# A change to a kernel

A Trainium2 kernel in raw Bass. Each change is traced through the code before it is run; then its result is given, and at the end why.

## The inputs

From the reference program:

~~~python
kernel_name = 'mk_seq_postln_d1_jaxref_r8_20e676'
_drawn_inputs = setup_inputs
def setup_inputs(seed: int=0):
    np.random.seed(seed)
    _w = jnp.asarray
    def _L0_attn_setup():
        import jax, jax.numpy as jnp
        import numpy as np
        N_HEAD = 32
        ROPE_BASE = 10000.0
        def _rope_cos_sin(T, n_elem, dtype):
            theta = 1.0 / ROPE_BASE ** (jnp.arange(0, n_elem, 2, dtype=dtype) / n_elem)
            seq_idx = jnp.arange(T, dtype=dtype)
            idx_theta = jnp.outer(seq_idx, theta)
            idx_theta2 = jnp.concatenate([idx_theta, idx_theta], axis=-1)
            return (jnp.cos(idx_theta2), jnp.sin(idx_theta2))
        def _apply_rope(x, cos, sin):
            d2 = x.shape[-1] // 2
            rot = jnp.concatenate([-x[..., d2:], x[..., :d2]], axis=-1)
            return x * cos + rot * sin
        key = jax.random.key(seed)
        k1, k2, k3, k4 = jax.random.split(key, 4)
        B, T, C = (1, 256, 512)
        s_in = 1.0 / np.sqrt(C)
        return {'x': jax.random.normal(k1, (B, T, C), jnp.float32), 'w_attn': jax.random.normal(k2, (3 * C, C), jnp.float32) * s_in, 'w_proj': jax.random.normal(k3, (C, C), jnp.float32) * s_in, 'adapter_wte': jax.random.normal(k4, (10, C), jnp.float32), 'gating': jnp.ones((1,), jnp.float32)}
    _L0_attn_in = _L0_attn_setup()
    def _L0_ffn_setup():
        import jax, jax.numpy as jnp
        import numpy as np
        TOP_K = 2
        SCALING = 32.0 / 64.0
        key = jax.random.key(seed)
        ks = jax.random.split(key, 6)
        Bsz, S, Din, Dout, R, E = (4, 256, 512, 512, 64, 16)
        x = jax.random.normal(ks[0], (Bsz, S, Din), dtype=jnp.float32)
        base_w = jax.random.normal(ks[1], (Dout, Din), dtype=jnp.float32) * 0.02
        base_b = jax.random.normal(ks[2], (Dout,), dtype=jnp.float32) * 0.02
        A = jax.random.normal(ks[3], (R, Din), dtype=jnp.float32) * (1.0 / np.sqrt(Din))
        B = jax.random.normal(ks[4], (E, Dout, R), dtype=jnp.float32) * 0.02
        router_w = jax.random.normal(ks[5], (E, Din), dtype=jnp.float32) * 0.02
        return {'x': x, 'base_w': base_w, 'base_b': base_b, 'A': A, 'B': B, 'router_w': router_w}
    _L0_ffn_in = _L0_ffn_setup()
    _d = {'L0_attn_x': _L0_attn_in['x'], 'L0_attn_w_attn': _L0_attn_in['w_attn'], 'L0_attn_w_proj': _L0_attn_in['w_proj'], 'L0_attn_adapter_wte': _L0_attn_in['adapter_wte'], 'L0_attn_gating': _L0_attn_in['gating'], 'L0_ffn_base_w': _L0_ffn_in['base_w'], 'L0_ffn_base_b': _L0_ffn_in['base_b'], 'L0_ffn_A': _L0_ffn_in['A'], 'L0_ffn_B': _L0_ffn_in['B'], 'L0_ffn_router_w': _L0_ffn_in['router_w']}
    _x0 = _d['L0_attn_x']
    _d['L0_attn_x'] = jax.random.normal(jax.random.fold_in(jax.random.key(seed), 1), (2, 1024, 512), dtype=_x0.dtype)
    del _x0
    return _d
def setup_inputs(seed=0):
    import zlib
    import numpy as np
    out = dict(_drawn_inputs(seed))
    spreads = {}
    factors = {'L0_ffn_base_b': 3.179}
    for name, (base, spread) in spreads.items():
        noise = np.random.default_rng([zlib.crc32(name.encode()), seed]).standard_normal(out[name].shape)
        drawn = base * np.exp(spread * noise) if base else spread * noise
        out[name] = jnp.asarray(drawn.astype(out[name].dtype))
    for name, factor in factors.items():
        out[name] = (out[name] * factor).astype(out[name].dtype)
    return out
~~~

## The kernel

This version passes the check below. Parts that the changes do not touch are left out, as marked.

~~~python
from contextlib import ExitStack
import concourse.bass as bass
from concourse import mybir
F32 = mybir.dt.float32
F32R = mybir.dt.float32r
I32 = mybir.dt.int32
ALU = mybir.AluOpType
ACT = mybir.ActivationFunctionType
AX = mybir.AxisListType
NB, T, C, H = 2, 1024, 512, 32
HD = C // H
J = 10
E, R = 16, 64
P = 128
CC = C // P
TT = 512
NTT = T // TT
BANK = 512
HG = 4
GB = H // HG
G = NB * GB
QT = T // P
# ... lines 23 to 27 left out
NEG = -3.0e38
VW = 32
EPS = 1e-5
NEWTON = 3
NORM_STEPS = 4 + 3 * NEWTON
HEAD = {"y_added": 2, "unit_full": 4, "unit_read": 8, "roped": 2, "part_low": 2,
        "value_read": 2, "adapter_shifted": 2, "x_high": 2, "x_low": 2, "pst0": 16, "pst1": 16}
MAX_BANKS = [
    [(0, 0, 1), (2, 0, 3)],
    [(1, 0, 2), (5, 4, 2)],
    [(3, 0, 4)],
    [(4, 0, 4)],
    [(4, 4, 1), (6, 4, 3)],
    [(5, 0, 4)],
    [(6, 0, 4)],
    [(7, 0, 4)],
    [(7, 4, 4)],
]
NMB = len(MAX_BANKS)
# ... lines 47 to 53 stand in the diff
LEAD = 8
ROWS_LAG = 2
CHUNKS = G // 2
def width(hf, kb):
    return min(BANK, (hf + 1) * BANK - kb * P)
def whole(hf, kb):
    return [[(h, hf, kb, 0)] for h in range(HG)]
def joint(hf, kb, kb2):
    return [[(h, hf, kb, 0), (h, hf, kb2, width(hf, kb))] for h in range(HG)]
def halves(*blocks):
    return [[(h, hf, kb, 0), (h + 2, hf, kb, width(hf, kb))] for hf, kb in blocks for h in range(2)]
TILE_STEPS = [whole(0, 0), halves((0, 2), (1, 6)), joint(0, 1, 3), whole(1, 0), joint(1, 5, 7), whole(1, 1),
              whole(1, 4), whole(1, 2), whole(1, 3)]
NS = len(TILE_STEPS)
SCORE_BANKS = HG * NS
SCORE_BUFS, MAX_BUFS, PT_BUFS = 3, 4, 6
PLACE = {(hf, kb, h): (st, i, col) for st, chunks in enumerate(TILE_STEPS) for i, pieces in enumerate(chunks)
         for h, hf, kb, col in pieces}
assert all(sum(width(hf, kb) for _, hf, kb, _ in pieces) == BANK for chunks in TILE_STEPS for pieces in chunks)
VALUE_STEPS = [(0, [0]), (0, [2]), (0, [1, 3]), (1, [0]), (1, [6]), (1, [5, 7]), (1, [1]), (1, [4]), (1, [2]), (1, [3])]
NPV = len(VALUE_STEPS)
LAST_VALUE = [max(i for i, (hf, _) in enumerate(VALUE_STEPS) if hf == half_) for half_ in range(2)]
# ... lines 76 to 78 left out
def chunks_of(i):
    hf, kbs = VALUE_STEPS[i]
    return sorted({PLACE[hf, kb, h][1] for kb in kbs for h in range(HG)})
def last_chunk(i):
    return HG * tile_of(i) + chunks_of(i)[-1]
READ_UP = [1 + max(i for i in range(NPV) if tile_of(i) == st) for st in range(NS)]
LAST_OF_PT = [max(st for st in range(NS) if (NS * (G - 1) + st) % PT_BUFS == i) for i in range(PT_BUFS)]
# ... lines 86 to 92 left out
def excess(g, w):
    return g >= EXCESS_FROM and bank_of(w) == EXCESS
def joined(g, w):
    return g >= EXCESS_FROM and bank_of(w) == JOINED
# ... lines 97 to 110 left out
SLOTS = NMX + 1
def place_slots():
    first, calc_at, rows_at, slot, tiles = [], None, None, 0, 0
    for c in range(SCORE_BANKS):
        first.append(slot)
        for _ in range(MAX_AT.count(c)):
# ... lines 117 to 122 left out
    assert slot == SLOTS and tiles == NMX
    return first + [SLOTS], calc_at, rows_at
# ... lines 125 to 132 left out
for _g in range(G):
    USE0.append(USE0[-1] + sum(held(_g, n) for n in range(SLOTS)))
MAX_TOTAL = USE0[G]
def use_of(g, slot):
    return USE0[g] + sum(held(g, n) for n in range(slot))
def slots_with(kind, g):
    return [n for n in range(SLOTS) if n != ROWS_AT and held(g, n) and kind(g + max_tile(n)[0], max_tile(n)[1])]
EXCESS_USES = [use_of(_g, n) for _g in range(G) for n in slots_with(excess, _g)]
EXCESS_CHUNK = {n: EXCESS_LAG + max(c for c in range(SCORE_BANKS) if FIRST[c] <= n) for n in slots_with(excess, EXCESS_FROM)}
assert len(EXCESS_CHUNK) == HG and all(max_tile(n)[0] == 1 for n in EXCESS_CHUNK)
def reads_before(use):
    return use - sum(u < use for u in EXCESS_USES)
def excess_before(g):
    return sum(len(slots_with(excess, n)) for n in range(min(g, G)))
def joins_read(g):
    return reads_before(use_of(g, slots_with(joined, g)[-1])) + 1
def head_of(w):
    pr, par, _ = max_of(w)
    return 2 * par + pr
EXCESS_HEADS = [head_of(max_tile(n)[1]) for n in slots_with(excess, EXCESS_FROM)]
# ... lines 153 to 184 left out
SOFT_TILE = 4 * sum(SOFT_STEPS)
def soft_before(a_, part_):
    return sum(SOFT_STEPS[p_] for _, p_ in SOFT_ORDER[:SOFT_ORDER.index((a_, part_))])
# ... lines 188 to 197 left out
def build(nc, d):
    with ExitStack() as ctx:
# ... lines 200 to 203 left out
        def sb(stack, name, shape, dt=F32):
            return stack.enter_context(nc.sbuf_tensor(name, shape, dt))
        q_parts = nc.dram_tensor("q_parts", (NB * H, PARTS, HD, T), F32, kind="Internal").ap()
        dens = nc.dram_tensor("dens", (2, T // BANK, HG, BANK), F32, kind="Internal").ap()
# ... lines 208 to 210 left out
        cmask = sb(ctx, "cmask", [P, BANK])
        mx = [sb(ctx, f"mx{i}", [P, 2, HG, QT]) for i in range(3)]
        mall = sb(ctx, "mall", [P, HG * QT])
        mneg = sb(ctx, "mneg", [P, 2, 2, 2 * QT], F32R)
        mrow = [sb(ctx, f"mrow{i}", [2 * HG * QT, P], F32R) for i in range(3)]
        with ExitStack() as v:
            v_all = sb(v, "v_all", [P, G, QT, HG * HD])
        b_low = sb(ctx, "b_low", [P, 4, CC, C], F32R)
        y_all = sb(ctx, "y_all", [P, CC, NB * T])
        with ExitStack() as a:
# ... lines 221 to 227 left out
            wqh = sb(a, "wqh", [P, CC, 2 * C], F32R)
            wql = sb(a, "wql", [P, CC, 2 * C], F32R)
            wvh = sb(a, "wvh", [P, CC, C], F32R)
            wvl = sb(a, "wvl", [P, CC, C], F32R)
            xs = sb(a, "xs", [P, 2, TT])
            part = [sb(a, f"part{i}", [P, PARTS, 2, TT], F32R) for i in range(2)]
            pat = [sb(a, f"pat{i}", [80, 4, P]) for i in range(2)]
            gate = sb(a, "gate", [P, 1])
            akm = sb(a, "akm", [P, 16])
            avm = sb(a, "avm", [80, 8])
            akbd = sb(a, "akbd", [P, 2, 2, 16, J])
            avbd = sb(a, "avbd", [80, 4, P])
            asum = sb(a, "asum", [P, 4, H])
            with ExitStack() as a0:
                at_raw = sb(a0, "at_raw", [P, CC, J])
                ath = sb(a0, "ath", [P, CC, 80], F32R)
                atl = sb(a0, "atl", [P, CC, 80], F32R)
            with ExitStack() as a1:
# ... lines 246 to 251 stand in the diff
        rev = sb(bc, "rev", [P, E])
        hr = [sb(bc, f"hr{i}", [P, R]) for i in range(2)]
        ex = [sb(bc, f"ex{i}", [P, E]) for i in range(2)]
        sm = sb(bc, "sm", [P, 72])
        rt = sb(bc, "rt", [P, 6, E])
        comb = [sb(bc, f"comb{i}", [P, E]) for i in range(2)]
        arl = sb(bc, "arl", [P, CC, R + E], F32R)
        sb(bc, "spare", [P, 688 - 2 * R - 4 * E - 72 - 6 * E - CC * (R + E)])
        qs, ks = [None] * 3, [None] * 3
        for i in range(3):
            qs[i] = sb(bc, f"qs{i}", [P, 2, T], F32R)
            ks[i] = sb(bc, f"ks{i}", [P, 2, T], F32R)
        vb = [sb(bc, f"vb{i}", [P, QT, HG, VW]) for i in range(2)]
        yts = sb(bc, "yts", [P, T])
        yv = sb(bc, "yv", [P, T])
        rspread = sb(bc, "rspread", [P, T])
        den = sb(bc, "den", [P, T // 32])
        rden = sb(bc, "rden", [P, T // 32])
# ... lines 270 to 288 left out
        x1, xb = ([v_all[:].rearrange("p g q n -> p (g q n)")[:, (2 * n + i) * C:(2 * n + i + 1) * C] for i in range(2)] for n in range(2))
        wfh, wfl, wbh0 = (buf[:].rearrange("p r t -> p (r t)").rearrange("p (c n) -> p c n", c=CC)
                          for buf in (qs[1], ks[1], ks[2]))
        with ExitStack() as b:
            pt = [sb(b, f"pt{i}", [P, HG, BANK]) for i in range(PT_BUFS)]
        with ExitStack() as c:
            xth = [sb(c, f"xth{i}", [P, CC, P], F32R) for i in range(2)]
            xtl = [sb(c, f"xtl{i}", [P, CC, P], F32R) for i in range(2)]
            wbh1 = sb(c, "wbh1", [P, CC, C], F32R)
            gth, gtl = (sb(c, name, [P, 8, P], F32R) for name in ("gth", "gtl"))
            bias = sb(c, "bias", [P, C])
            gbuf = [sb(c, f"g{i}", [P, E, R]) for i in range(2)]
            outb = [sb(c, f"outb{i}", [P, C]) for i in range(2)]
        bank = [psum(f"bank{i}", 2 * 512) for i in range(4)]
        def half(i, dt=None):
            return bank[i // 2][:, 512 * (i % 2):512 * (i % 2) + 512]
        def max_out(use):
            if EARLY[1] <= use <= NMX:
                return half(LATE_BANKS[(use - EARLY[1]) % MAX_BUFS])
            return half(6 + use % 2) if use < EARLY[1] else half(SCORE_BUFS + use % MAX_BUFS)
        values_out = half(SCORE_BUFS + MAX_BUFS)
# ... lines 310 to 316 stand in the diff
            return not isinstance(value, int) or value > 0
        def apart(eng, value):
            if not isinstance(value, int):
                eng.sem_inc(S("carrier"), 1)
        def S(name):
            if name not in s:
                s[name] = sem(name)
            return s[name]
        def three(pe, out, lh, ll, rh, rl, first, last):
            pe.matmul(out, lh, rh, start=first, stop=False)
            pe.matmul(out, ll, rh, start=False, stop=False)
            return pe.matmul(out, lh, rl, start=False, stop=last)
        NU = 4
        NV = 12
        TILES = NB * NTT
        xT_d = d["xT"].rearrange("(c p) t -> p c t", p=P)
        wT_d = d["w_attnT"].rearrange("(c p) n -> p c n", p=P)
        y_flat = y_all[:].rearrange("p c t -> p (c t)")
        v_flat = v_all[:].rearrange("p g q n -> p (g q n)")
        wst = [v_flat[:, i * CC * C:(i + 1) * CC * C].rearrange("p (c n) -> p c n", c=CC) for i in range(4)]
        wbl0, wbl1 = (b_low[:, n] for n in (2, 3))
        WEIGHTS = [(wph[:], wpl[:]), (wfh, wfl), (wbh0, wbl0), (wbh1[:], wbl1)]
# ... lines 339 to 344 left out
        W_PARTS = [tuple((wv if n0 == 2 * C else wq)[:, cs_, n0 % (2 * C):n0 % (2 * C) + C] for wq, wv in ((wqh, wvh), (wql, wvl)))
# ... lines 346 to 348 left out
        def issue_group(eng, g, slot, done, picks=(0, 1)):
            for pick in picks:
                dst, src = ((qs[slot], q_parts), (ks[slot], k_parts))[pick]
                heads = src[g * HG:(g + 1) * HG].rearrange("(r a) s d t -> a s d r t", a=2)
# ... lines 353 to 358 left out
        def _(sp):
            sp.nop().then_inc(S("pst0"), HEAD["pst0"])
            sp.nop().then_inc(S("pst1"), HEAD["pst1"])
            def load_w(i):
                cs_, n0 = W_PIECES[i]
                sp.dma_start(w_raw[:, cs_, n0:n0 + C], wT_d[:, cs_, n0:n0 + C]).then_inc(S(f"w{i}_ld"), 16)
            for c_ in range(CC):
                sp.dma_start(x_quarter(c_), xT_d[:, c_, 0:TT]).then_inc(S(f"x{c_}_ld" if c_ else "x_ld"), 16)
# ... lines 367 to 376 left out
            sp.dma_start(cmask[:, BANK - P:], d["cmask"]).then_inc(S("mask_ld"), 16)
# ... lines 378 to 389 left out
            def load_group(g, picks=(0, 1)):
                if g >= 3:
                    sp.wait_ge(S("score_full"), SCORE_BANKS * (g - 2))
                issue_group(sp, g, slot_of(g), f"qk{g % 3}", picks)
# ... lines 394 to 406 left out
            for b in range(NB):
                for u in range(NTT):
# ... lines 409 to 416 left out
                    if tau + 2 == TILES:
                        load_x(*divmod(tau + 1, NTT), tau + 1, 1)
                    if not more:
                        sp.wait_ge(S("unit_full"), HEAD["unit_full"] + NU * TILES)
                        load_group(1)
                    store_unit(b, u, tau, 2)
                    if tau == TILES - 3:
                        sp.wait_ge(S("pst0"), HEAD["pst0"] + 16 * 4 * NTT * 2)
                        sp.wait_ge(S("unit_full"), HEAD["unit_full"] + NU * (tau + 1))
                        issue_group(sp, 0, 1, "qk_early")
                    if tau == TILES - 2:
                        sp.wait_ge(S("unit_full"), HEAD["unit_full"] + NU * (tau + 1))
                        load_group(0)
                        load_ones([slot_of(0)], "ones0_ld")
                    store_unit(b, u, tau, 3)
            store_max(0, NMX)
            sp.wait_ge(S("value_full"), NV * TILES)
            load_ones([slot_of(1), slot_of(2)], "ones_ld")
            for n in range(2):
                sp.wait_ge(S(f"pst{n}"), HEAD[f"pst{n}"] + 16 * 4 * TILES * 2)
            def load_weight(n, c_):
                name, k0 = CW[n]
                sp.dma_start(wst[n][:, c_], d[name].rearrange("(c p) n -> p c n", p=P)[:, k0 + c_]).then_inc(S(f"cw{n}_ld"), 16)
            def move_den(g, i):
                q0 = i * BANK
                sp.wait_ge(S("y_copied"), 2 * g + i + 1)
                if g > 0:
                    sp.wait_ge(S("den_inverted"), g)
                sp.dma_start(den[HALF * i:HALF * (i + 1)], yts[HD:P:VW, q0:q0 + BANK]).then_inc(S(f"den{i}_moved"), 16)
            def move_y(g, i):
                r0, q0 = HALF * (g % 2), i * BANK
                sp.wait_ge(S("y_copied"), 2 * g + i + 1)
                if g >= 2:
                    sp.wait_ge(S("y_added"), HEAD["y_added"] + 2 * (g // 2 - 1) + i + 1)
                for h in range(HG):
                    sp.dma_start(yv[r0 + HD * h:r0 + HD * h + HD, q0:q0 + BANK], yts[VW * h:VW * h + HD, q0:q0 + BANK]
                                 ).then_inc(S(f"y{i}_moved"), 16)
            def spread_den(g):
                r0 = HALF * (g % 2)
                sp.wait_ge(S("den_inverted"), g + 1)
                if g >= 2:
                    sp.wait_ge(S("den_spread"), 16 * HG * (g - 1))
                sp.dma_start(dens[g % 2].rearrange("i h (a b) -> (i h a) b", b=T // 32), rden[:]).then_inc(S("den_stored"), 16)
                sp.wait_ge(S("den_stored"), 16 * (g + 1))
                for h in range(HG):
                    sp.dma_start(rspread[r0 + HD * h:r0 + HD * h + HD].rearrange("p (i c) -> p i c", c=BANK), dens[g % 2, :, h].partition_broadcast(HD)
                                 ).then_inc(S("den_spread"), 16)
            def sp_group(g):
# ... lines 465 to 485 stand in the diff
                if g + 1 < G:
                    store_max(g + 1, use_of(g, ROWS_AT))
                for n, c_ in WEIGHTS_AT.get(g, []):
                    sp.wait_ge(S("max_read"), joins_read(g - 1))
                    load_weight(n, c_)
                if g == G - 2:
                    sp.dma_start(rev[:], d["rev"]).then_inc(S("rev_ld"), 16)
            x_d, o_d = d["x"], d["out"]
            def load_xin(t, m):
                if ahead(t - 1):
                    sp.wait_ge(S("x1_built"), t - 1)
                sp.dma_start(xin[m], x_d[bass.ds(t * P, P), :]).then_inc(S(f"xin{m}"), 16)
            def store_out(t, m):
                sp.wait_ge(S("out_built"), t + 1)
                sp.dma_start(o_d[bass.ds(t * P, P), :], outb[m][:]).then_inc(S(f"ost{m}"), 16)
            for g in range(G):
                sp_group(g)
            sp.wait_ge(S("pv_done"), NPV * G)
            sp.dma_start(bias[:], d["base_b"].partition_broadcast(P)).then_inc(S("bias_ld"), 16)
            move_y(G - 1, 0)
            move_den(G - 1, 1)
            move_y(G - 1, 1)
# ... lines 508 to 518 left out
        def _(gp):
# ... lines 520 to 522 left out
            def remainder(tau, j):
                gp.wait_ge(S("part_high"), 4 * tau + j + 1)
                gp.tensor_tensor(part[j % 2][:, 1], rope[j % 2][:], part[j % 2][:, 0], ALU.subtract).then_inc(S("part_low"), 1)
            def divide(k, i):
                g, n = 2 * k + 1, 2 * k + i
                q0 = i * BANK
                gp.wait_ge(S("den_spread"), 16 * HG * (g + 1))
                gp.wait_ge(S(f"y{i}_moved"), 16 * HG * (g + 1))
                gp.wait_ge(S("y_added"), HEAD["y_added"] + n)
                gp.tensor_tensor(yv[:, q0:q0 + BANK], yv[:, q0:q0 + BANK], rspread[:, q0:q0 + BANK], ALU.mult
# ... lines 533 to 535 left out
                ydst = y_all[:, k % CC, t0:t0 + BANK]
                gp.tensor_tensor(ydst, ydst, yv[:, q0:q0 + BANK], ALU.add).then_inc(S("y_added"), 1)
            def build_v(g):
                if g >= 2:
                    gp.wait_ge(S("pv_done"), NPV * (g - 1))
                gp.wait_ge(S("v_set"), 2)
                gp.tensor_copy(vb[g % 2][:, :, :, 0:HD], v_all[:, g].rearrange("p q (h e) -> p q h e", e=HD)
# ... lines 543 to 552 left out
            def split_y(t, m):
# ... lines 554 to 557 left out
                    gp.wait_ge(S("proj_full"), t - 1)
                    apart(gp, t)
                src = y_all[:, :, bass.ds(t * P, P)]
                gp.tensor_copy(yth[m], src).then_inc(S("y_high"), 1)
                gp.wait_ge(S("y_high"), t + 1)
                apart(gp, t)
                gp.tensor_tensor(ytl[m], src, yth[m], ALU.subtract).then_inc(S("y_low"), 1)
            def negate_q(g):
                gp.wait_ge(S(f"qk{(g + 1) % 3}"), 16 * LOADS * ((g + 1) // 3 + 1))
                gp.wait_ge(S("excess_copied"), excess_before(g))
                gp.wait_ge(S("diag_masked"), len(MASKED) * (g - 1) + sum(last_chunk(i) <= NEGATE_AT for i in MASKED))
                for par in range(2):
                    r0 = HALF * par
                    gp.tensor_scalar(nq[r0:r0 + KR], qs[slot_of(g + 1)][r0:r0 + KR, :, T - P:].bitcast(F32), -1.0, None, ALU.mult
                                     ).then_inc(S("q_negated"), 1)
                    gp.wait_ge(S("q_negated"), 2 * (g + 1 - EXCESS_FROM) + par + 1)
            def mask_excess(g, i):
                blk = excess_buf(g, EXCESS_HEADS[i])[:, BANK - P:]
                gp.wait_ge(S("excess_copied"), excess_before(g) + i + 1)
                gp.affine_select(out=blk, in_=blk, compare_op=ALU.is_ge, fill=0.0, base=0,
                                 pattern=[[-1, P]], channel_multiplier=1).then_inc(S("excess_masked"), 1)
            def split_proj(c_):
                gp.wait_ge(S("cw0_ld"), 16 * (c_ + 1))
                gp.tensor_copy(wph[:, c_], wst[0][:, c_]).then_inc(S("wp_high"), 1)
                gp.wait_ge(S("wp_high"), c_ + 1)
                gp.tensor_tensor(wpl[:, c_], wst[0][:, c_], wph[:, c_], ALU.subtract).then_inc(S("wp_low"), 1)
            def mask_diagonal(g, i):
                hf, kbs = VALUE_STEPS[i]
                chunks = chunks_of(i)
                buf = pt[(NS * g + tile_of(i)) % PT_BUFS][:, chunks[0]:chunks[-1] + 1]
                gp.wait_ge(S("exp_done"), g * SCORE_BANKS + last_chunk(i) + 1)
                cols = sorted({PLACE[hf, kb, h][2] for kb in kbs for h in range(HG)})
                for col in cols:
                    blk = buf[:, :, col:col + P]
                    last = gp.affine_select(out=blk, in_=blk, compare_op=ALU.is_ge, fill=0.0, base=0,
                                            pattern=[[0, len(chunks)], [1, P]], channel_multiplier=-1)
                last.then_inc(S("diag_masked"), 1)
            def gp_group(g):
                if g == G - 2:
                    split_y(0, 0)
                    split_y(1, 1)
                for c in range(SCORE_BANKS):
                    if g in SPLIT_GROUPS and c == SPLIT_AT:
                        split_proj(SPLIT_GROUPS.index(g))
                    for i, slot in enumerate(slots_with(excess, g)):
# ... lines 603 to 618 left out
            gp.wait_ge(S("pv_done"), NPV * G)
# ... lines 620 to 645 left out
        def _(act):
            act.nop().then_inc(S("value_read"), HEAD["value_read"])
            act.nop().then_inc(S("x_high"), HEAD["x_high"])
            def w_high(i):
                cs_, n0 = W_PIECES[i]
                act.wait_ge(S(f"w{i}_ld"), 16)
# ... lines 652 to 658 left out
            def x_high_first(c_):
                act.wait_ge(S(f"x{c_}_ld" if c_ else "x_ld"), 16)
# ... lines 661 to 681 left out
            for b in range(NB):
                for u in range(NTT):
                    tau = NTT * b + u
                    def v_out(a_):
                        return v_all[:, bass.ds(b * GB, GB), u * 4 + a_, :]
# ... lines 687 to 735 left out
            def evac_y(g, i):
                act.wait_ge(S("pv_done"), NPV * g + LAST_VALUE[i] + 1)
                if g > 0:
                    act.wait_ge(S(f"den{i}_moved"), 16 * g)
                    act.wait_ge(S(f"y{i}_moved"), 16 * HG * g)
                act.copy(yts[:, i * BANK:(i + 1) * BANK], values_out).then_inc(S("y_copied"), 1)
            def hi_x(t, m):
                act.wait_ge(S("x1_transposed"), t + 1)
                if isinstance(t, int) and t == 0:
                    act.wait_ge(S("pv_done"), (G - 1) * NPV + READ_UP[LAST_OF_PT[0]])
# ... lines 746 to 766 left out
            def act_group(g):
                for c in range(SCORE_BANKS):
                    st, h = divmod(c, HG)
# ... lines 770 to 777 left out
                    if c == HG and g == 0:
# ... lines 779 to 784 left out
                    if h == 0 and k >= PT_BUFS:
                        act.wait_ge(S("pv_done"), NPV * ((k - PT_BUFS) // NS) + READ_UP[(k - PT_BUFS) % NS])
# ... lines 787 to 792 left out
            act.wait_ge(S("pv_done"), NPV * G)
# ... lines 794 to 807 left out
        def _(ve):
            ve.memset(cmask[:, 0:BANK - P], 0.0).then_inc(S("mask_cleared"), 1)
# ... lines 810 to 813 left out
            def w_low(i):
                cs_, n0 = W_PIECES[i]
                ve.wait_ge(S("w_high"), i + 1)
                ve.tensor_tensor(W_PARTS[i][1], w_raw[:, cs_, n0:n0 + C], W_PARTS[i][0], ALU.subtract).then_inc(S("w_low"), 1)
            def x_low(tau, m, hf):
                ve.wait_ge(S("x_high"), HEAD["x_high"] + 2 * tau + hf + 1)
                ve.tensor_tensor(xl[m][:, 2 * hf:2 * hf + 2], xs[:],
                                 xh[m][:, 2 * hf:2 * hf + 2], ALU.subtract).then_inc(S("x_low"), 1)
            def x_low_first(c_):
# ... lines 823 to 826 left out
                ve.tensor_tensor(xl[0][:, c_], x_quarter(c_), xh[0][:, c_], ALU.subtract
# ... lines 828 to 833 left out
            ve.tensor_tensor(atl[:].rearrange("p c (h j) -> p c h j", j=J),
                             at_raw[:].unsqueeze(2).to_broadcast([P, CC, 8, J]),
                             ath[:].rearrange("p c (h j) -> p c h j", j=J), ALU.subtract).then_inc(S("adapter_low"), 1)
# ... lines 837 to 855 left out
            def rotate(tau, u, j):
                n = 4 * tau + j
                ve.wait_ge(S("unit_full"), HEAD["unit_full"] + n + 1)
                if n < 8:
                    ve.wait_ge(S(f"cs{u}_ld"), 16)
# ... lines 861 to 872 left out
                ve.tensor_tensor(ro[:, 0], ro[:, 0], rtmp[0][:], ALU.subtract)
                ve.tensor_tensor(ro[:, 1], ro[:, 1], rtmp[1][:], ALU.add).then_inc(S("roped"), 1)
            def soft_shift(tau, a_):
# ... lines 876 to 881 left out
                ve.tensor_tensor(asb[a_ % 2][:], sc, asum[:, 0].unsqueeze(2).to_broadcast([P, H, J]),
                                 ALU.subtract).then_inc(S("adapter_shifted"), 1)
# ... lines 884 to 894 left out
            def max_bank(g, w, use):
                pr, par, pieces = max_of(w)
                h = 2 * par + pr
                ve.wait_ge(S("max_full"), use + 1)
                src, m = max_out(use), g % 3
                if joined(g, w):
                    i = EXCESS_HEADS.index(h)
                    ve.wait_ge(S("excess_masked"), excess_before(g - 1) + i + 1)
                    ve.tensor_tensor_reduce(src, src, excess_buf(g - 1, h), 1.0, NEG, ALU.add, ALU.max,
                                            mx[m][:, 1, h, QT - 1:QT]).then_inc(S("max_read"), 1)
                    return
                col, last = 0, None
                for qt, k0, nk in pieces:
                    blk = src[:, col:col + nk * P]
                    if k0 + nk == qt + 1:
                        last = ve.tensor_tensor_reduce(blk, blk, cmask[:, BANK - nk * P:], 1.0, NEG, ALU.add, ALU.max,
                                                       mx[m][:, 0, h, qt:qt + 1])
                    else:
                        last = ve.tensor_reduce(mx[m][:, 1, h, qt:qt + 1], blk, AX.X, ALU.max)
# ... lines 914 to 921 stand in the diff
                ve.wait_ge(S("max_joined"), g + 1)
                rows = mall[:].rearrange("p (a n) -> p a n", a=2)
                ve.tensor_scalar(mneg[:, :, 0], rows, -1.0, None, ALU.mult).then_inc(S("max_neg_high"), 1)
                ve.wait_ge(S("max_neg_high"), g + 1)
                ve.scalar_tensor_tensor(out=mneg[:, :, 1], in0=rows, scalar=-1.0, in1=mneg[:, :, 0],
                                        op0=ALU.mult, op1=ALU.subtract).then_inc(S("max_negated"), 1)
            def copy_rows(g, use):
                ve.wait_ge(S("max_full"), use + 1)
                ve.tensor_copy(mrow[g % 3][:], max_out(use)[0:2 * HG * QT, 0:P]
                               ).then_inc(S("max_read"), 1)
            ve.wait_ge(S("c_ld"), 16 * 4)
            ve.wait_ge(S("mask_ld"), 16)
            ve.wait_ge(S("max_cleared"), 3)
            ve.wait_ge(S("mask_cleared"), 1)
            for b in range(NB):
                for u in range(NTT):
                    tau = NTT * b + u
                    rotate(tau, u, 0)
                    rotate(tau, u, 1)
# ... lines 941 to 957 left out
                    rotate(tau, u, 2)
                    if tau + 1 == TILES:
                        for w in range(*LATE_ROTATE):
                            max_bank(0, w, w)
                    rotate(tau, u, 3)
            for w in range(LATE_ROTATE[1], NMX):
                max_bank(0, w, w)
            max_rows(0, NMX)
            copy_rows(0, NMX)
            ve.wait_ge(S("roped"), HEAD["roped"] + 4 * TILES)
            def invert(g):
                for i in range(2):
                    ve.wait_ge(S(f"den{i}_moved"), 16 * (g + 1))
                if g > 0:
                    ve.wait_ge(S("den_stored"), 16 * g)
                ve.reciprocal(rden[:], den[:]).then_inc(S("den_inverted"), 1)
            def ve_group(g):
                for slot in range(SLOTS if g < G - 1 else 0):
                    if slot == CALC_AT and g + 1 < G:
# ... lines 977 to 983 stand in the diff
                        continue
                    if slot == ROWS_AT:
                        copy_rows(g + 1, use_of(g, slot))
                    else:
                        n, w = max_tile(slot)
                        max_bank(g + n, w, use_of(g, slot))
            for w in range(LEAD):
                max_bank(1, w, NMX + 1 + w)
            ve.wait_ge(S("value_full"), NV * TILES)
# ... lines 993 to 1002 stand in the diff
                ve.tensor_tensor(low, x_bank(t), high, ALU.subtract).then_inc(S("x1_low"), 1)
            def lo_g(t):
                for i, (c0, nc_) in enumerate(g_halves(t)):
                    ve.wait_ge(S("g_high"), t + 1 + i)
                    high, low = (part_[:, c0:c0 + nc_].rearrange("p c n -> p (c n)") for part_ in expanded(t))
                    ve.tensor_tensor(low, bank[0][:, c0 * P:(c0 + nc_) * P], high, ALU.subtract).then_inc(S("g_low"), 1)
            def add_residual(t, m):
                ve.wait_ge(S("proj_full"), t + 1)
                ve.wait_ge(S(f"xin{m}"), 16 * ((t >> 1) + 1) if not isinstance(t, int) else 16 * (t // 2 + 1))
                ve.tensor_tensor(xin[m], xin[m], half(PROJ_BANK), ALU.add).then_inc(S("attn_summed"), 1)
            def add_ff(t, m):
                ve.wait_ge(S("ff_full"), t + 1)
                ve.wait_ge(S("x1_biased"), t + 1)
                ve.tensor_tensor(xb[m], xb[m], half(FF_BANK[m]), ALU.add).then_inc(S("ff_summed"), 1)
            def norms(j, m):
                sure = not isinstance(j, int)
                work = []
                if sure or j < NTC:
# ... lines 1021 to 1035 left out
                for c_, src, _, _ in work:
                    last = ve.bn_stats(sm[:, 16 + 6 * c_:22 + 6 * c_], src)
                link(last, alone=True)
                for c_, _, _, _ in work:
# ... lines 1040 to 1044 left out
                if not sure and j == NTC + 2:
                    link(ve.tensor_scalar(sm[:, 38:39], v, -0.5, None, ALU.mult))
                    for _ in range(NEWTON):
                        link(ve.scalar_tensor_tensor(out=u, in0=y, scalar=sm[:, 38:39], in1=y, op0=ALU.mult, op1=ALU.mult))
                        link(ve.scalar_tensor_tensor(out=y, in0=u, scalar=1.5, in1=y, op0=ALU.add, op1=ALU.mult))
                for _ in range(NEWTON if sure or j < NTC + 2 else 0):
# ... lines 1051 to 1053 left out
                for c_, src, out, done in work:
# ... lines 1055 to 1061 left out
                    ve.tensor_scalar(out, src, sm[:, 28 + 2 * c_:29 + 2 * c_], sm[:, 34 + c_:35 + c_],
                                     ALU.subtract, ALU.mult).then_inc(S(done), 1)
# ... lines 1064 to 1104 left out
                link(ve.scalar_tensor_tensor(out=sm[:, 67:68], in0=sm[:, 9 + o:10 + o], scalar=1e-6, in1=sm[:, 66:67],
                                             op0=ALU.mult, op1=ALU.add))
                sync()
                link(ve.reciprocal(sm[:, 68:69], sm[:, 67:68]))
                sync()
                if ahead(t - 1):
                    ve.wait_ge(S("g_built"), t - 1)
                ve.tensor_scalar(comb[m][:], rt[:, 5], sm[:, 68:69], 0.5, ALU.mult, ALU.mult).then_inc(S("combine"), 1)
                if isinstance(t, int):
                    assert step[0] == 13 * (t + 1)
            ve.wait_ge(S("score_full"), (G - 1) * SCORE_BANKS)
            split(1)
            norms(0, 0)
            ve.wait_ge(S("ar_ld"), 16)
            ve.tensor_copy(arh[:], ar_raw).then_inc(S("ar_high"), 1)
            ve.wait_ge(S("ar_high"), 1)
            ve.tensor_tensor(arl[:], ar_raw, arh[:], ALU.subtract).then_inc(S("ar_low"), 1)
            invert(G - 2)
            split(2)
# ... lines 1124 to 1131 stand in the diff
                sure = not isinstance(j, int)
                if not sure and j == NTC + 1:
                    lo_g(j - 2)
                if sure or j >= 3:
                    add_ff(j - 3, 1 - m)
                if not sure and j == 1:
                    lo_x(1, 1)
# ... lines 1139 to 1152 stand in the diff
            add_ff(NTC - 1, (NTC - 1) % 2)
            norms(NTC + 2, (NTC + 2) % 2)
        @block.tensor
        def _(pe):
            pe.nop().then_inc(S("unit_full"), HEAD["unit_full"])
            pe.wait_ge(S("mask_cleared"), 1)
            for _ in range(WARM_UP):
                pe.matmul(half(7)[:, 0:BANK - P], cmask[:, 0:P], cmask[:, 0:BANK - P], start=True, stop=True)
            def adapter():
                pe.wait_ge(S("adapter_low"), 1)
                for i, (piece, bk) in enumerate(((W_K, 6), (W_V, 7))):
                    pe.wait_ge(S("w_low"), piece + 1)
                    high, low = W_PARTS[piece]
                    for c_ in range(CC):
                        last = three(pe, half(bk)[0:80], ath[:, c_], atl[:, c_], high[:, c_], low[:, c_], c_ == 0, c_ == CC - 1)
                    last.then_inc(S(("adapter_k_full", "adapter_v_full")[i]), 1)
            def adapter_transposes():
                pe.wait_ge(S("c_ld"), 16 * 4)
                pe.wait_ge(S("adapter_k_copied"), 1)
# ... lines 1172 to 1257 left out
            def score(g, c):
                st, i = divmod(c, HG)
# ... lines 1260 to 1272 left out
                for h, hf, kb, col in TILE_STEPS[st][i]:
                    r0, n_ = HALF * (h % 2), width(hf, kb)
                    last = pe.matmul(score_out(g, c)[:, col:col + n_], ks[slot_of(g)][r0:r0 + KX, h // 2, kb * P:(kb + 1) * P],
                                     qs[slot_of(g)][r0:r0 + KX, h // 2, (hf + 1) * BANK - n_:(hf + 1) * BANK], start=True, stop=True)
                last.then_inc(S("score_full"), 1)
            def max_scores(g, w, use, slot):
# ... lines 1279 to 1281 left out
                if excess(g, w):
                    pe.wait_ge(S("q_negated"), 2 * (g + 1 - EXCESS_FROM))
                    pe.matmul(out, qs[slot][r0:r0 + KR, pr, T - P:], ks[slot][r0:r0 + KR, pr, BANK:], start=True, stop=False)
                    pe.matmul(out, nq[r0:r0 + KR, pr], ks[slot][r0:r0 + KR, pr, 0:BANK], start=False, stop=True
                              ).then_inc(S("max_full"), 1)
                    return
                for qt, k0, nk in pieces:
                    last = pe.matmul(out[:, col:col + nk * P], qs[slot][r0:r0 + KR, pr, qt * P:(qt + 1) * P],
                                     ks[slot][r0:r0 + KR, pr, k0 * P:(k0 + nk) * P], start=True, stop=True)
# ... lines 1291 to 1296 left out
            def keep_on(out, n=BANK):
                pe.matmul(out[:, 0:n], ident[:], cmask[:, 0:n], start=True, stop=True)
            def trans_rows(g, use):
# ... lines 1300 to 1303 left out
                pe.transpose(out[0:2 * HG * QT, 0:P], mneg[:].rearrange("p a s n -> p (a s n)").bitcast(F32),
# ... lines 1305 to 1377 left out
            def weighted(g, i):
# ... lines 1379 to 1389 left out
                for kb in kbs:
                    for h in range(HG):
                        st, n, col = PLACE[hf, kb, h]
                        n_ = width(hf, kb)
                        last = pe.matmul(values_out[VW * h:VW * h + VW, BANK - n_:], vb[g % 2][:, kb, h, :],
                                         pt[(NS * g + st) % PT_BUFS][:, n, col:col + n_],
                                         start=(kb == 0), stop=(i == LAST_VALUE[hf] and kb == kbs[-1]))
                last.then_inc(S("pv_done"), 1)
            def pe_group(g):
                slots = FIRST if g else [first_slots(c) for c in range(SCORE_BANKS)] + [SLOTS]
# ... lines 1400 to 1457 left out
            def ar(t, m, parts=range(CC)):
# ... lines 1459 to 1468 left out
                high, low = x_parts(t, m)
                for c_ in parts:
                    last = three(pe, router_bank(t)[:, 0:R + E], high[:, c_], low[:, c_], arh[:, c_], arl[:, c_],
# ... lines 1472 to 1485 left out
            pe_last()
            for i in range(NPV):
                if i == NPV - 1:
                    t_x(1, 1)
                if values_at(G - 1)[i] >= SCORE_BANKS:
                    weighted(G - 1, i)
            proj(2, 0)
            def t_g(t, m):
                pe.wait_ge(S("g_built"), t + 1)
                if ahead(t):
                    pe.wait_ge(S("g_low"), t)
                else:
                    pe.wait_ge(S("exp_done"), G * SCORE_BANKS)
                gf = gbuf[m][:].rearrange("p e r -> p (e r)")
                for c_ in range(8):
                    last = pe.transpose(bank[0][:, c_ * P:(c_ + 1) * P], gf[:, c_ * P:(c_ + 1) * P], ident[:])
                last.then_inc(S("g_transposed"), 1)
            def base(t, m):
                if ahead(t - 1):
# ... lines 1505 to 1517 stand in the diff
                        t_g(t + 1, 1 - m)
                    if isinstance(t, int) and t == NTC - 1 and c_ == CC:
                        pe.wait_ge(S("g_low"), t + 2)
                    wbh, wbl = ((wbh0, wbl0), (wbh1, wbl1))[c_ // CC]
                    last = three(pe, half(FF_BANK[m]), high[:, c_], low[:, c_], wbh[:, c_ % CC], wbl[:, c_ % CC], False, c_ == 7)
                last.then_inc(S("ff_full"), 1)
            def pe_c(j, m):
                sure = not isinstance(j, int)
                if sure or 3 <= j <= NTC:
                    t_x(j - 1, 1 - m)
                if sure or 3 <= j <= NTC:
                    t_g(j - 2, m)
                if not sure and j == 2:
                    t_g(0, m)
                if not sure and j == NTC - 1:
                    proj(j, m)
                if sure or 2 <= j <= NTC:
                    ar(j - 1, 1 - m)
                if sure or 3 <= j < NTC - 1:
# ... lines 1537 to 1585 left out
~~~

## The check

Each version is built for the chip and then run in the instruction-level simulator with its race detector on. The run must end, and the outputs must be finite and agree with the reference within bounds. A version can fail by a data race, a semaphore race, a deadlock, NaN or inf, wrong values, a read of memory that it has not written, or a refusal by the build. The simulator fills memory that was never written with NaN and refuses most reads of bytes that still belong to an earlier tile.

## Change 1, to the kernel above

~~~diff
--- before.py
+++ after.py
@@ -47,7 +47,8 @@
 JOINED, EXCESS = 7, 8
 BANK_ORDER = [[[2, 1, 0, 3, EXCESS, 5, JOINED, 4, 6], [2, 0, 6, 1, 5, 4, EXCESS, 3, JOINED]],
               [[2, 4, EXCESS, 3, 6, 0, 5, JOINED, 1], [3, 4, 6, 0, 5, EXCESS, 2, 1, JOINED]]]
-EXCESS_FROM = 4
+EXCESS_FROM = 2
+SLOT_CLEARED = [0, 1]
 EXCESS_LAG = 1
 NEGATE_AT = 22
 NMX = HG * NMB
@@ -246,6 +247,8 @@
                 asb = [sb(a1, f"asb{i}", [P, H, J]) for i in range(2)]
                 pa = [sb(a1, f"pa{i}", [P, H, J]) for i in range(4)]
         bc = ctx.enter_context(ExitStack())
+        with ExitStack() as e:
+            first_excess = sb(e, "first_excess", [P, HG, BANK])
         wph = sb(bc, "wph", [P, CC, C], F32R)
         wpl = sb(bc, "wpl", [P, CC, C], F32R)
         arh = sb(bc, "arh", [P, CC, R + E], F32R)
@@ -310,7 +313,7 @@
         def score_out(g, c):
             return half(LAST_BANKS[c % len(LAST_BANKS)] if g == G - 1 else (g * SCORE_BANKS + c) % SCORE_BUFS)
         def excess_buf(g, h):
-            return v_all[:, g + 1 - HG + h].rearrange("p q n -> p (q n)")
+            return v_all[:, g + 1 - HG + h].rearrange("p q n -> p (q n)") if g + 1 >= HG else first_excess[:, h]
         block = ctx.enter_context(nc.Block())
         s = {}
         def ahead(value):
@@ -465,21 +468,24 @@
                 if g == G - 1:
                     sp.wait_ge(S("max_read"), reads_before(MAX_TOTAL))
                     sp.dma_start(ar_raw, d["arT"].rearrange("(c p) n -> p c n", p=P)).then_inc(S("ar_ld"), 16)
+                if g + 2 < G:
+                    load_group(g + 2, [0])
+                if g > 0:
+                    move_y(g - 1, 0)
+                if g == G - 1:
                     sp.wait_ge(S("pv_done"), (G - 1) * NPV)
                     load_xin(0, 0)
                     load_xin(1, 1)
+                if g > 0:
+                    move_den(g - 1, 1)
+                    move_y(g - 1, 1)
+                if g + 2 < G:
+                    load_group(g + 2, [1])
+                if g == G - 1:
                     sp.wait_ge(S("v_built"), G)
                     for n in (2, 3):
                         for c_ in range(CC):
                             load_weight(n, c_)
-                if g + 2 < G:
-                    load_group(g + 2, [0])
-                if g > 0:
-                    move_y(g - 1, 0)
-                    move_den(g - 1, 1)
-                    move_y(g - 1, 1)
-                if g + 2 < G:
-                    load_group(g + 2, [1])
                 if g > 0:
                     spread_den(g - 1)
                 move_den(g, 0)
@@ -914,8 +920,8 @@
                     col += nk * P
                 last.then_inc(S("max_read"), 1)
             def max_rows(g, use):
-                if EXCESS_FROM <= g:
-                    ve.wait_ge(S("slot_cleared"), min(g + 1 - EXCESS_FROM, 3))
+                if EXCESS_FROM <= g and SLOT_CLEARED[0] + 3 <= g:
+                    ve.wait_ge(S("slot_cleared"), sum(n + 3 <= g for n in SLOT_CLEARED))
                 ve.wait_ge(S("max_read"), reads_before(use))
                 ve.tensor_reduce(mall[:], mx[g % 3][:].rearrange("p s h q -> p (h q) s"), AX.X, ALU.max
                                  ).then_inc(S("max_joined"), 1)
@@ -977,7 +983,7 @@
                         max_rows(g + 1, use_of(g, slot))
                     if slot == FIRST[INVERT_AT] and g > 0:
                         invert(g - 1)
-                    if slot == SLOTS - 1 and EXCESS_FROM - 3 <= g < EXCESS_FROM:
+                    if slot == SLOTS - 1 and g in SLOT_CLEARED:
                         ve.wait_ge(S("max_joined"), g + 1)
                         ve.memset(mx[g % 3][:, 0, :, QT - 1], NEG).then_inc(S("slot_cleared"), 1)
                     if not held(g, slot) or slot in slots_with(excess, g):
@@ -993,10 +999,12 @@
             for g in range(G):
                 ve_group(g)
             def split(n):
-                ve.wait_ge(S(f"cw{n}_ld"), 16 * CC)
-                ve.tensor_copy(WEIGHTS[n][0], wst[n]).then_inc(S("cweight_high"), 1)
-                ve.wait_ge(S("cweight_high"), n)
-                ve.tensor_tensor(WEIGHTS[n][1], wst[n], WEIGHTS[n][0], ALU.subtract).then_inc(S("cweight_low"), 1)
+                for c_ in range(CC):
+                    high, low, raw = WEIGHTS[n][0][:, c_], WEIGHTS[n][1][:, c_], wst[n][:, c_]
+                    ve.wait_ge(S(f"cw{n}_ld"), 16 * (c_ + 1))
+                    ve.tensor_copy(high, raw).then_inc(S("cweight_high"), 1)
+                    ve.wait_ge(S("cweight_high"), CC * (n - 1) + c_ + 1)
+                    ve.tensor_tensor(low, raw, high, ALU.subtract).then_inc(S("cweight_low"), 1)
             def lo_x(t, m):
                 ve.wait_ge(S("x1_high"), t + 1)
                 high, low = (part_.rearrange("p c n -> p (c n)") for part_ in x_parts(t, m))
@@ -1124,8 +1132,6 @@
             lo_x(0, 0)
             norms(1, 1)
             route(0, 0)
-            ve.wait_ge(S("pv_done"), (G - 1) * NPV + READ_UP[LAST_OF_PT[1]])
-            split(3)
             ve.wait_ge(S("pv_done"), G * NPV)
             ve.wait_ge(S("rev_ld"), 16)
             def ve_c(j, m):
@@ -1139,14 +1145,15 @@
                 if sure or 3 <= j <= NTC:
                     lo_x(j - 1, 1 - m)
                 if not sure and j == 2:
+                    lo_g(0)
                     norms(2, 0)
-                    lo_g(0)
                 if sure or 3 <= j <= NTC:
                     lo_g(j - 2)
                 if sure or 2 <= j <= NTC:
                     route(j - 1, 1 - m)
                 if not sure and j == 1:
                     invert(G - 1)
+                    split(3)
                 if sure or j >= 3:
                     norms(j, m)
             drive_tiles(ve, ve_c)
@@ -1505,13 +1512,13 @@
                     pe.wait_ge(S("ff_summed"), t - 1)
                 elif isinstance(t, int) and t == 0:
                     pe.wait_ge(S("y_copied"), 2 * G)
-                pe.wait_ge(S("cweight_low"), 1)
+                pe.wait_ge(S("cweight_low"), CC)
                 high, low = x_parts(t, m)
                 for c_ in range(CC):
                     three(pe, half(FF_BANK[m]), high[:, c_], low[:, c_], wfh[:, c_], wfl[:, c_], c_ == 0, False)
             def delta(t, m):
                 pe.wait_ge(S("g_low"), t + 1)
-                pe.wait_ge(S("cweight_low"), 3)
+                pe.wait_ge(S("cweight_low"), 3 * CC)
                 high, low = expanded(t)
                 for c_ in range(8):
                     if isinstance(t, int) and t == NTC - 2 and c_ == LAST_EXPANDED:
~~~

### Trace

1. The hunks in order.
   - `EXCESS_FROM` goes from 4 to 2, and `SLOT_CLEARED = [0, 1]` is new.
   - `first_excess`, [P, 4, 512] fp32, is allocated in a stack `e` that closes before `wph`.
   - `excess_buf` returns `first_excess[:, h]` where `g + 1 < 4`.
   - `sp_group`: in the last group, `load_xin` and the loads of `wst[2]`, `wst[3]` move behind parts of `move_y`/`move_den`.
   - `max_rows`: new condition and count on `slot_cleared`.
   - `ve_group`: the memset of `mx` runs for g in {0, 1}.
   - `split(n)`: one pass becomes four per-`c_` passes. It touches `cw{n}_ld`, `cweight_high` and `cweight_low`.
   - The `pv_done` wait and `split(3)` before the tile loop go. `split(3)` lands in `ve_c` at j == 1, and `lo_g(0)` goes before `norms(2, 0)`.
   - PE waits on `cweight_low` become 4 and 12.

2. `first_excess` space. It takes 4*512*4 = 8192 bytes per partition. `wph` takes 4*512*4 = 8192 bytes and is allocated next at the same offset. Peak space does not grow. `first_excess` itself is SBUF fp32, legal for ScalarE, GpSimd and VectorE.

3. Which groups use it? `slots_with(excess, g)` tests `g + max_tile(n)[0]`, and the assert fixes that offset at 1 for these slots. The first group with an excess slot is 1, for the maxima of group 2. Groups 1 and 2 use `first_excess`. Group 3 gives `v_all[:, 0..3]`, exactly what it gave before. Group 1 reads for `joined(2, w)` with count `excess_before(1) + i + 1` = i + 1, matching the increments from zero.

4. Can `wph` be written while `first_excess` is live? `split_proj` writes `wph[:, c_]` after `cw0_ld`. Those bytes come from `load_weight` after `max_read` reaches `joins_read(g - 1)`. `wst[0]` covers `v_all` groups 0 to 3, which group 3's excess still uses, so loading is later than group 2's joined reads. This use closes on that wait. Earlier occupants belong to stack `a`, whose layout is partly left out. An excess copy follows a group-1 matmul, which PE issues after its projections and after the maxima of group 0 were read.

5. `negate_q`. The first `q_negated` value is 2*(1+1-2)+par+1 = 1, 2. PE waits for 2*(2+1-2) = 2 in `max_scores(2, ...)`, so the base is consistent. The `qk2` count is 16*LOADS*(2//3+1) = 16*LOADS, issued by `load_group(2)` in `sp_group(0)` with no `score_full` wait. The storage of `nq` stands in left-out lines.

6. The `mx` clearing. Excess groups leave `mx[:, 0, h, QT-1]` unwritten, so it must hold NEG. Groups 0 and 1 dirty `mx[0]` and `mx[1]`; the memsets at the last slot of groups 0 and 1 clean them for groups 3 and 4. Group 2 is the first user of `mx[2]` and relies on the initial clear, counted by `max_cleared` 3; its extent is in left-out lines. `max_rows(3)` waits for 1, `max_rows(4)` and later for 2, and two increments exist. Group 3's lead tiles start late in group 1, after the memset of `mx[0]`. No wrong count appears.

7. Reordered SP commands in group 15. `move_y(14, 0)` needs `y_copied` 29. The `pv_done` wait for 15*NPV needs ACT's evacuation of the first half of group 14, which depends on `den0_moved` 16*14 and `y0_moved` 16*4*14, both issued by the end of `sp_group(14)`. No cycle. `load_xin` still stands behind its `pv_done` wait, the weights behind `v_built` G and behind the `max_read` wait at the top. `invert(14)` needs `den1_moved` 240, now issued sooner. `spread_den(14)` follows it as before.

8. The removed `pv_done` wait protected `wbh1`, which shares bytes with the `pt` buffers. `split(3)` now sits after `ve.wait_ge(S("pv_done"), G * NPV)`, a stronger wait. PE's `delta` waits for `cweight_low` 12. The increments are 4 for each of n = 1, 2, 3, total 12; `base` waits for 4 after `split(1)`. `cweight_high` waits run 1..4, 5..8, 9..12. These counts agree, and `split(3)` does not wait on `delta`.

9. The loads that `split` waits for. Are the intermediate values of `cw{n}_ld` sound? The writer is:
   `for n in (2, 3): for c_ in range(CC): load_weight(n, c_)`,
   each ending `.then_inc(S(f"cw{n}_ld"), 16)`. Four DMAs for n = 2 are issued back to back with no wait between, all on one semaphore. The old wait `16 * CC` = 64 demanded every increment of all four, so it was unambiguous. The new first wait is 16*(0+1) = 16, then 32, 48, 64.

10. Test of value 16 by hand. The Trainium skill's DMA page (DMA: Bandwidth & Descriptors) says the 16 increments come from engines that finish independently, and that two DMAs in flight on one semaphore let a wait for the earlier count pass on the later one's increments. With c_=0 at 12 and c_=1 at 4, the semaphore reads 16 while part of `wst[2][:, 0]` is not landed. `ve.tensor_copy(high, raw)` then reads bytes a DMA is still writing. The same holds at 32 and 48.

11. Could another wait order it? Between the issue of c_=0 and c_=1 SP has none. VectorE, before `split(2)`, waits in `invert(14)` for the den moves, which SP issues ahead of the weights, so they say nothing of weight completion. Before `split(3)` stand `pv_done` and `invert(15)`, whose `den_stored` 240 comes from a store that SP issues behind the weight loads. The skill's same page states that completion is not FIFO per issuing engine. The suspicion for `cw2_ld` therefore stays open in the printed lines.

12. The existing `split_proj` waits on `cw0_ld` at 16*(c_+1), which looks like a counterexample. Its loads are listed by `WEIGHTS_AT` and its splits by `SPLIT_GROUPS`, over several groups, with a `max_read` wait before each load; a chain through the group may order them. Where loads run back to back and are awaited one by one, the code gives each its own semaphore: `x_ld`, `x1_ld` and so on, and `w{i}_ld`. That contrast supports the finding for `cw2_ld`.

13. Moving `lo_g(0)` before `norms(2, 0)` waits on `g_high` 1 and 2. These follow `t_g(0)` on PE, which needs `g_built` from `route(0, 0)`, already issued before the tile loop. No dependence on `norms(2, 0)` shows in the printed lines.

14. Weighing. Excess slots, slot clearing and SP order close in the printed lines apart from the extent of the initial `mx` clear and the place of `nq`. The open fault is the shared DMA semaphore awaited at partial counts: different increments can meet the wait at 16. A detector of semaphore races should name that before values matter, and the data race on `wst[2][:, 0]` is its consequence. The forecast is a semaphore race.

Verdict before the run: it fails with a semaphore race (chance of passing: 30 in 100).

### Result

The version failed with a semaphore race.

~~~text
SemaphoreRace: DVE (I-5543) waits for semaphore $151 cw2_ld >= 16, which can be met by SP (I-792) (incremented it to 16) and also by SP (I-795) (incremented it to 64): on hardware the wait may pass after either.
~~~

## Trying a fix

Steps 9 and 10 found this: I-792 and I-795 are the first and fourth increments of `cw2_ld` (16 and 64), I-5543 the first wait in `split(2)`. Only `16 * CC` names all four loads; the shared line changes the waits for n = 1 and 3 too.

~~~diff
--- before.py
+++ after.py
@@ -1002,5 +1002,5 @@
                 for c_ in range(CC):
                     high, low, raw = WEIGHTS[n][0][:, c_], WEIGHTS[n][1][:, c_], wst[n][:, c_]
-                    ve.wait_ge(S(f"cw{n}_ld"), 16 * (c_ + 1))
+                    ve.wait_ge(S(f"cw{n}_ld"), 16 * CC)
                     ve.tensor_copy(high, raw).then_inc(S("cweight_high"), 1)
                     ve.wait_ge(S("cweight_high"), CC * (n - 1) + c_ + 1)
~~~

Four loads of 16 make 64, so each wait in `split` now needs every load of its weight and no smaller set can meet it. The four passes and the counts 4 and 12 on `cweight_low` stay. No space or semaphore is added, and the loads do not depend on `split`. The remaining risk is a second fault behind the first, likely in left-out storage such as `nq` or the neighbours of `first_excess`. Chance of passing: 77 in 100.

The patched version passed the check.

The pass confirms that `16 * CC` removes the race on `cw2_ld`; it was not run on a chip. The patch cures the fault, with more order than one piece needs: `split` now waits for all four loads before its first `tensor_copy`, so the change's overlap of splitting with later loads is given up. The four passes remain. No run named a race on `cw1_ld` or `cw3_ld`. The loads behind `cw1_ld` are issued from `WEIGHTS_AT`, which is left out, so the printed lines do not show whether n = 1 needed mending.

## Why change 1 failed

The rule that decides the case comes from the Trainium skill's page "DMA: Bandwidth & Descriptors": the engines finish independently, so of DMAs in flight on one semaphore a partial count names no particular one. Before the change, the wait for `16 * CC` protected these lines. A chip would be harmed too: `ve.tensor_copy(high, raw)` could read bytes not yet landed in `wst[2][:, 0]`. No run here shows such wrong values.

The trace in hindsight. The forecast was right, and steps 9 to 11, which decided it, hold for `cw2_ld`. Step 13 errs in a detail: it lets `lo_g(0)` wait on `g_high` 1 and 2. `lo_g(t)` starts its waits at `t + 1`, and `delta(t)` waits for `g_low` at `t + 1`, with `t + 2` only for the last tile. These counts fit one piece for tile 0, so only the wait for 1; `g_halves` itself is left out.

The failing run settles the doubt for `cw2_ld` at 16; for 32 and 48 the same lines speak, but the message names none. Left-out lines or a guess carry step 4 (`WEIGHTS_AT`, the layout of stack `a`), step 5 (storage of `nq`), step 6 (extent of the first `mx` clear), step 12 (the chain for `cw0_ld`) and step 13 (who increments `g_built`; the printed end of `route` waits for it and increments `combine`). The patched version passed with all of these in place. It kept the partial waits on `cw0_ld` in `split_proj`, so the check accepts those too, though the chain of step 12 stays unprinted.

To carry over. When one wait for the full count of several DMAs is cut into waits for partial counts, check whether the DMAs on that semaphore can be in flight together. If they can, a partial count names no particular load.
